# A change to a kernel

A Trainium2 kernel in raw Bass. Each change is traced through the code before it is run; then its result is given, and at the end why.

## The inputs

The reference program's inputs, by name, type and shape:

~~~text
L0_attn_x: float32 [4, 1024, 256]
L0_attn_Wq: float32 [256, 256]
L0_attn_Wk: float32 [256, 16]
L0_attn_Wv: float32 [256, 16]
L0_attn_Wo: float32 [256, 256]
L0_ffn_gate_weight: float32 [32, 256]
L0_ffn_gate_up_proj: float32 [32, 192, 256]
L0_ffn_down_proj: float32 [32, 256, 96]
L0_ffn_similarity: float32 [32, 32]
~~~

## The kernel

This version passes the check below. Parts that the changes do not touch are left out, as marked.

~~~python
from contextlib import ExitStack
import concourse.bass as bass
from concourse import mybir
F32 = mybir.dt.float32
F32R = mybir.dt.float32r
BF16 = mybir.dt.bfloat16
U32 = mybir.dt.uint32
ALU = mybir.AluOpType
ACT = mybir.ActivationFunctionType
AX = mybir.AxisListType
P = 128
B, T, D = 4, 1024, 256
H, HD = 16, 16
KC = D // P
N = B * T
TILES = N // P
CH = 512
HALVES = T // CH
GH = 4
GPB = H // GH
GROUPS = B * GPB
KB = T // P
VW = 32
PARTS = 3
Q_PART = (0, 0, 0, 1, 1, 2)
K_PART = (0, 1, 2, 0, 1, 0)
SROWS = 16 * len(Q_PART)
MROWS = SROWS + PARTS
NEG = -1.0e30
SCALE = float(HD) ** -0.5
E, FF = 32, 96
TOPK, SEL = 8, 4
THRESH = 0.5
QE = 4
QUADS = E // QE
QF = QE * FF
QJ = QF // P
GUW = 2 * KC * QF
WQ = GUW + QJ * D
STAGE = WQ // 3
# ... lines 41 to 46 left out
def max_units():
    units = []
    for qt in range(KB):
        for k0 in range(0, (qt + 1) * P, CH):
            keys = min((qt + 1) * P - k0, CH)
            per = CH // keys
            for h0 in range(0, GH, per):
                units.append([(h, qt, k0, keys, (h - h0) * keys) for h in range(h0, min(h0 + per, GH))])
    return units
STEPS = steps_of_group()
NS = len(STEPS)
# ... lines 58 to 75 stand in the diff
    for s in range(NS):
        for h in range(GH):
            spent += width[s] + P
# ... lines 79 to 85 stand in the diff
    with ExitStack() as ctx:
        q_dram = nc.dram_tensor("q_parts", (PARTS, B, HALVES, GPB, HD, GH, CH), BF16, kind="Internal").ap()
# ... lines 88 to 114 stand in the diff
        v_done = sem("a_v_done")
        p1_done = sem("a_p1_done")
        rest_done = sem("a_rest_done")
        p2_done = sem("a_p2_done")
# ... lines 119 to 121 left out
        stored = [sem(f"a_stored{s}") for s in range(2)]
        STORES = 16 * (2 + PARTS + 1)
        rows = lambda j: P if j < 2 else HD
# ... lines 125 to 141 stand in the diff
                        dst = q_dram[:, bass.ds(b, 1), s, 2 * j:2 * j + 2]
                        sp.dma_start(dst.rearrange("c o g d h t -> (o g d h) c t"), parts[s][:, j]).then_inc(stored[s], 16)
                    for blk, copies in ((0, 3), (3, 2), (5, 1)):
                        dst = k_dram[bass.ds(b, 1), HD * blk:HD * (blk + copies), s * CH:(s + 1) * CH]
                        sp.dma_start(dst.rearrange("o (c d) t -> (o d) c t", d=HD),
                                     parts[s][0:HD, 2, 0:copies, :]).then_inc(stored[s], 16)
# ... lines 148 to 178 stand in the diff
                    for k in range(CH // P):
                        last = nc.tensor.transpose(v_ps[s][:, k * P:(k + 1) * P], kvT[s][:, k * P:(k + 1) * P], ident[:])
                    last.then_inc(v_done, 1)
                for s in range(2):
                    chunk(0, s, False)
                with pe.Fori(1, B) as b:
                    for s in range(2):
# ... lines 186 to 191 stand in the diff
                    act.wait_ge(mm_done, n * 3 + 1)
                    if reused:
                        act.wait_ge(v_done, n - 1)
                        act.wait_ge(rest_done, n * 3 - 5)
                    nc.scalar.copy(kvT[s][0:2 * HD, :], qk_ps[s][2][0:2 * HD, :]).then_inc(kvT_ready, 1)
                    act.wait_ge(kvT_ready, n + 1)
                    if reused:
                        act.wait_ge(stored[s], b * STORES)
                    nc.scalar.copy(parts[s][0:HD, 2, 0, :], kvT[s][0:HD, :]).then_inc(p1_done, 1)
                    for j in range(2):
                        act.wait_ge(mm_done, n * 3 + j + 2)
# ... lines 203 to 209 stand in the diff
                    for s in range(2):
                        chunk(b, s, True)
            @block.vector
            def _(dve):
                for s in range(2):
# ... lines 215 to 239 stand in the diff
                    for s in range(2):
# ... lines 241 to 265 stand in the diff
        mrest = sb("b_mrest", [16, 2, 2, P], F32)
# ... lines 267 to 277 stand in the diff
        o_copied = sem("b_o_copied")
        o_stored = [sem(f"b_o_stored{c}") for c in range(HALVES)]
        ring_ready = sem("b_ring_ready")
        ring_free = sem("b_ring_free")
        mx_ready = sem("b_mx_ready")
        vec_chain = sem("b_vec_chain")
        mrow_ready = sem("b_mrow_ready")
        m_loaded = [sem(f"b_m_loaded{h}") for h in range(2)]
        staged = [sem(f"b_staged{r}") for r in range(2)]
        cut = sem("b_cut")
        share = ring_share()
        def over_groups(eng, first, both, last):
            first(0, 0)
            with eng.Fori(0, GROUPS // 2 - 1) as i:
                both(i * 2 + 1, 1)
                both(i * 2 + 2, 0)
            last(GROUPS - 1, 1)
# ... lines 295 to 321 stand in the diff
                        sp.dma_start(qs[r][SROWS + c:SROWS + c + 1, half], mrow[:, half, c, :]).then_inc(m_loaded[half], 16)
                def store(G, c):
                    sp.wait_ge(o_copied, G * HALVES + c + 1)
                    tiles = CH // P
# ... lines 326 to 337 stand in the diff
                m_rows(1, 1, 0)
                store(0, 0)
                def group(G, r, more_a=True):
                    load_b(G + 1, 1 - r, G - 1)
                    m_rows(G, r, 1)
                    store(G - 1, 1)
                    if more_a:
                        load_a(G + 2, r, G)
                    m_rows(G + 1, 1 - r, 0)
                    store(G, 0)
# ... lines 348 to 353 left out
                with sp.Fori(1, GROUPS // 2 - 1) as i:
                    group(i * 2, 0)
                    group(i * 2 + 1, 1)
# ... lines 357 to 386 stand in the diff
                                                km[r][0:SROWS, k0:k0 + keys], start=True, stop=not diag)
                        if diag:
                            last = nc.tensor.matmul(bank[:, col + keys - P:col + keys], identb[:], maskS[:],
                                                    start=False, stop=True)
                    last.then_inc(ring_ready, 1)
# ... lines 392 to 419 left out
                def group(G, r, more, fresh=False):
                    nxt, u = 1 - r, 0
                    if more:
                        pe.wait_ge(a_loaded[nxt], ((G + 1) // 2 + 1) * LOADS_A)
                    for s in range(NS):
                        for h in range(GH):
                            scores(G, r, s, h)
                            if h == GH - 1:
                                if s >= 1:
# ... lines 429 to 442 stand in the diff
            @block.scalar
            def _(act):
                def group(G, r, fresh):
                    for s, (c, kb) in enumerate(STEPS):
                        o = first_col(c, kb)
                        for h in range(GH):
                            if h == 0 and not (fresh and s < 2):
                                act.wait_ge(pv_done, G * NS + s - 1)
                            x = s * GH + h
                            act.wait_ge(st_ready, G * XS + x + 1)
                            nc.scalar.activation(pr[s % 2][:, h, o:CH], st_ps[x % BANKS][:, o:CH],
                                                 ACT.Exp, scale=SCALE).then_inc(exp_done, 1)
                        if s == KB // HALVES + 1:
                            copy_out(G, 0, fresh)
                        if s == 1 and not fresh:
                            copy_out(G - 1, 1, False)
                def copy_out(G, c, fresh):
                    if not fresh:
                        act.wait_ge(o_stored[c], G * 16)
                    act.wait_ge(pv_done, G * NS + (KB // HALVES if c == 0 else NS))
                    nc.scalar.copy(osb[c][:], pv_ps[c][:]).then_inc(o_copied, 1)
                over_groups(act, lambda G, r: group(G, r, True), lambda G, r: group(G, r, False),
                            lambda G, r: group(G, r, False))
# ... lines 466 to 514 stand in the diff
                    q, part = divmod(j, 3)
                    if part < 2:
                        src = guT[:, q, part * STAGE:(part + 1) * STAGE]
                    else:
                        src = dT[:, q, :]
                    pool.dma_start(stage[r][:], src).then_inc(staged[r], 16)
                fetch(0, 0)
                fetch(1, 1)
                for j in range(PIECES):
# ... lines 524 to 526 left out
                    nc.gpsimd.tensor_copy(w_hi[:, at], stage[r][:]).then_inc(cut, 1)
                    pool.wait_ge(cut, 2 * j + 1)
                    nc.gpsimd.tensor_tensor(w_lo[:, at], stage[r][:], w_hi[:, at].bitcast(F32),
                                            ALU.subtract).then_inc(cut, 1)
                    if j + 2 < PIECES:
# ... lines 532 to 553 stand in the diff
        attn = sb("c_attn", [P, D])
        aT = [sb(f"c_aT{i}", [P, KC, P], F32R) for i in range(2)]
        z = sb("c_z", [P, D])
# ... lines 557 to 561 left out
        top, idx, idxf = sb("c_top", [P, TOPK]), sb("c_idx", [P, TOPK], U32), sb("c_idxf", [P, TOPK])
# ... lines 563 to 574 left out
        xT = [sb(f"c_xT{i}", [P, KC, P], F32R) for i in range(2)]
# ... lines 576 to 583 left out
        ob = sb("c_ob", [P, D])
        g_ps = [ps(f"c_g{r}") for r in range(2)]
# ... lines 586 to 593 stand in the diff
        g_done, u_done = sem("c_g_done"), sem("c_u_done")
        tanh_done = sem("c_tanh_done")
        a_done = sem("c_a_done")
        c_done = sem("c_c_done")
        h_done = sem("c_h_done")
# ... lines 599 to 605 stand in the diff
        aT_hi, aT_lo = sem("c_aT_hi"), sem("c_aT_lo")
        wo_done = sem("c_wo_done")
# ... lines 608 to 626 left out
        chain = sem("c_chain")
        def gu_cols(q, gu, c):
            at = q * WQ + (gu * KC + c) * QF
            return slice(at, at + QF)
        def d_cols(q, j):
            at = q * WQ + GUW + j * D
            return slice(at, at + D)
# ... lines 634 to 651 stand in the diff
                sp.wait_ge(z_done, 1)
                load_x(1)
                with sp.Fori(0, TILES) as t:
# ... lines 655 to 665 left out
            def _(pe):
# ... lines 667 to 682 left out
                def turn(n, q):
                    r = q % 2
                    pe.wait_ge(h_done, n + 1)
                    for j in range(QJ):
                        last = nc.tensor.transpose(hT_ps[r][:, j * P:(j + 1) * P], hh[r][:, j * P:(j + 1) * P], ident[:])
                    last.then_inc(hT_done, 1)
# ... lines 689 to 700 left out
                def turn_outputs(T, first=False):
                    pe.wait_ge(ot_loaded, T * 16 + 16)
                    if not first:
                        pe.wait_ge(simrow_ready, T)
                    for g in range(GPB):
                        last = nc.tensor.transpose(m_ps[:, g * P:(g + 1) * P], ot[:, g, :], ident[:])
                    last.then_inc(oT_done, 1)
# ... lines 708 to 738 left out
                turn(0, 0)
                with pe.Fori(0, TILES) as t:
# ... lines 741 to 756 stand in the diff
                            turn_x1(t + 1)
                        if s == 4:
                            similar(t + 1)
            @block.scalar
            def _(act):
# ... lines 762 to 766 left out
                def high(n, r):
                    act.wait_ge(hT_done, n + 1)
                    nc.scalar.copy(hT[r][0][:], hT_ps[r][:, 0:QF]).then_inc(hi_done, 1)
# ... lines 770 to 793 left out
                with act.Fori(0, TILES) as t:
                    for s in range(QUADS):
                        n = t * QUADS + s + 2
                        tanh(n, s % 2, False)
                        if s == 1:
                            attn_high(t + 1)
# ... lines 800 to 808 stand in the diff
                            exps(t + 1)
                        if s == 4:
# ... lines 811 to 822 stand in the diff
                nc.vector.tensor_tensor(wo[1][:], wo_f[:], wo[0][:].bitcast(F32), ALU.subtract).then_inc(set_up, 1)
                nc.vector.tensor_tensor(gate[1][:], gate_f[:], gate[0][:].bitcast(F32), ALU.subtract).then_inc(set_up, 1)
                nc.vector.copy_predicated(simb[:], ident[:].bitcast(U32), ones[:]).then_inc(set_up, 1)
                nc.vector.memset(coef[:], 0.0).then_inc(set_up, 1)
                dve.wait_ge(set_up, SETUP)
                count = [0]
# ... lines 829 to 854 left out
                def normalise(T):
                    m = m_ps[:].rearrange("p (g h r) -> p g h r", g=GPB, h=GH)
                    dve.wait_ge(oT_done, T + 1)
                    k = link(nc.vector.reciprocal(rsum[:], m[:, :, :, HD]))
                    then(k)
                    nc.vector.tensor_tensor(attn[:].rearrange("p (g h d) -> p g h d", g=GPB, h=GH), m[:, :, :, 0:HD],
                                            rsum[:].unsqueeze(3).to_broadcast([P, GPB, GH, HD]),
                                            ALU.mult).then_inc(attn_ready, 1)
# ... lines 863 to 955 left out
                before = count[0]
                count[0] = 0
                per = CHAIN
                with dve.Fori(0, TILES) as t:
                    base[0] = t * per + before
# ... lines 961 to 966 stand in the diff
                            logits_max(t + 1)
                        if s == 5:
# ... lines 969 to 976 stand in the diff
                            x1_low(t + 1)
                        if s == 3:
# ... lines 979 to 982 left out
                        if s == QUADS - 1:
                            dve.wait_ge(d_done, t * QUADS + QUADS)
# ... lines 985 to 1039 left out
    keys, queries = np.arange(P)[None, :], np.arange(P)[:, None]
# ... lines 1041 to 1067 left out
~~~

## The check

Each version is built for the chip and then run in the instruction-level simulator with its race detector on. The run must end, and the outputs must be finite and agree with the reference within bounds. A version can fail by a data race, a semaphore race, a deadlock, NaN or inf, wrong values, a read of memory that it has not written, or a refusal by the build. The simulator fills memory that was never written with NaN and refuses most reads of bytes that still belong to an earlier tile. The race detector takes semaphore waits and drains, with what follows from them, as order. Queue order serves between TensorE's matmuls and transposes, except in the row-tile case below; on another engine it does not order a compute instruction's write after an earlier compute instruction's read, whatever the distance. It also counts as data races, when nothing orders them, two engines on one PSUM bank and 32-partition quadrant, reads included; two matmuls from different row tiles of one tiling mode into one bank and quadrant; and two Pool instructions in which different Q7 cores both read or both write the same 16 partitions, the cores being counted from each operand's start partition. A wait on an engine's compute instruction covers its earlier compute instructions. Most reads of SBUF or PSUM bytes last written under another tensor's name are refused, padding included.

## Change 1, to the kernel above

~~~diff
--- before.py
+++ after.py
@@ -58,18 +58,25 @@
 XS = NS * GH
 UNITS = max_units()
 UNITS_A = [u for u in UNITS if u[0][1] < KB // 2]
+TURN_B = 1
 A_LAG = 3
-RING_A = len(UNITS_A) + A_LAG
+TURN_A = len(UNITS_A) + A_LAG + 1
 RING = len(UNITS) + 2
 BANKS = 3
 def ring_bank(u):
-    return u % BANKS if u < RING - 1 else 0
-def ring_before(u):
-    if u == 0:
-        return -1
-    if u < BANKS:
-        return u - BANKS - 1
-    return u - BANKS
+    return (TURN_B + 1 if u == TURN_B else u - (u > TURN_B)) % BANKS
+def ring_before(u, first):
+    if u == TURN_B:
+        return TURN_B - 2
+    if u == TURN_B + 2 and not first:
+        return TURN_B
+    return u - BANKS - (TURN_B < u <= TURN_B + BANKS)
+def ring_uses(G, u):
+    if isinstance(G, int) and G == 0:
+        return u - (u > TURN_B)
+    return G * RING - 1 + u
+def unit_of(u):
+    return UNITS[u - (u > TURN_B) - (u > TURN_A)]
 def ring_share():
     width = [CH - first_col(c, kb) for c, kb in STEPS]
     spent, marks = 0.0, {}
@@ -79,7 +86,7 @@
             if h == GH - 1:
                 spent += 4 * width[s - 1]
             marks[s, h] = spent
-    return {k: round((RING - 1) * v / spent) for k, v in marks.items()}
+    return {k: round(RING * v / spent) for k, v in marks.items()}
 def moe_block(
     nc, xT, x, Wq, Wk, Wv, Wo, gateT, guT, dT, sim, ident, iota, rankw, maskS, maskST, out,
 ):
@@ -88,27 +95,89 @@
         k_dram = nc.dram_tensor("k_stack", (B, SROWS, T), BF16, kind="Internal").ap()
         v_dram = nc.dram_tensor("v_ones", (B, P, KB, VW), F32, kind="Internal").ap()
         o_dram = nc.dram_tensor("o_sums", (TILES, P, GPB, P), F32, kind="Internal").ap()
-        project(nc, xT, Wq, Wk, Wv, ident, q_dram, k_dram, v_dram)
         w_hi = ctx.enter_context(nc.sbuf_tensor("w_hi", [P, QUADS * WQ], F32R))
         w_lo = ctx.enter_context(nc.sbuf_tensor("w_lo", [P, QUADS * WQ], F32R))
-        attend(nc, q_dram, k_dram, v_dram, o_dram, guT, dT, w_hi, w_lo, ident, maskS, maskST)
-        experts(nc, o_dram, x, Wo, gateT, sim, ident, iota, rankw, w_hi, w_lo, out)
-def project(nc, xT, Wq, Wk, Wv, ident_d, q_dram, k_dram, v_dram):
+        stacks = ctx.enter_context(ExitStack())
+        ahead = Ahead(nc, ctx, stacks, q_dram, k_dram, v_dram)
+        project(nc, xT, Wq, Wk, Wv, ident, maskS, maskST, q_dram, k_dram, v_dram, w_hi, ahead)
+        attend(nc, o_dram, guT, dT, w_hi, w_lo, Wo, gateT, sim, iota, rankw, ahead)
+        stacks.close()
+        experts(nc, o_dram, x, w_hi, w_lo, out, ahead)
+class Ahead:
+    LOADS_A, LOADS_B = 16 * (PARTS + 1), 16 * (PARTS + 2)
+    CONSTS = 16 * (SEL + 4)
+    def __init__(self, nc, ctx, stacks, q_dram, k_dram, v_dram):
+        sb = lambda name, shape, dt, ctx=ctx: ctx.enter_context(nc.sbuf_tensor(name, shape, dt))
+        sem = lambda name: ctx.enter_context(nc.semaphore(name))
+        self.q_dram, self.k_dram, self.v_dram = q_dram, k_dram, v_dram
+        self.ident = sb("ident", [P, P], F32)
+        self.ident_loaded = sem("ident_loaded")
+        self.simb = sb("c_simb", [P, P], F32)
+        self.iota = sb("c_iota", [P, E], F32)
+        self.rankw = sb("c_rankw", [P, SEL], F32)
+        self.wo_f = sb("c_wo_f", [P, KC, D], F32)
+        self.gate_f = sb("c_gate_f", [P, KC, E], F32)
+        self.ot = sb("c_ot", [P, GPB, P], F32)
+        self.sim_zero = sem("c_sim_zero")
+        self.consts = sem("c_consts")
+        self.ot_loaded = sem("c_ot_loaded")
+        self.masks = sb("b_masks", [P, 2, P], F32, stacks)
+        self.identb = sb("b_identb", [P, P], BF16, stacks)
+        self.maskS = sb("b_maskS", [P, P], BF16, stacks)
+        self.maskST = sb("b_maskST", [P, P], BF16, stacks)
+        self.masks_loaded, self.masks_ready = sem("b_masks_loaded"), sem("b_masks_ready")
+        self.ones_ready = sem("b_ones_ready")
+        self.qs = [sb(f"b_qs{r}", [P, HALVES, GH, CH], BF16, stacks) for r in range(2)]
+        self.km = [sb(f"b_km{r}", [P, T], BF16, stacks) for r in range(2)]
+        self.ks = [sb(f"b_ks{r}", [P, T], BF16, stacks) for r in range(2)]
+        self.vs = [sb(f"b_vs{r}", [P, KB, VW], F32, stacks) for r in range(2)]
+        self.a_loaded = [sem(f"b_a_loaded{r}") for r in range(2)]
+        self.b_loaded = [sem(f"b_b_loaded{r}") for r in range(2)]
+    def load_q(self, sp, G, r, c, done):
+        at = 0
+        for part in range(PARTS):
+            copies = Q_PART.count(part)
+            src = self.q_dram[part, bass.ds(G // GPB, 1), c, bass.ds(G % GPB, 1)].rearrange("o g d h t -> (o g) d (h t)")
+            sp.dma_start(self.qs[r][at:at + HD * copies, c].rearrange("d h t -> d (h t)"),
+                         src.to_broadcast([copies, HD, GH * CH])).then_inc(done, 16)
+            at += HD * copies
+    def load_a(self, sp, G, r):
+        self.load_q(sp, G, r, 0, self.a_loaded[r])
+        sp.dma_start(self.km[r][0:SROWS, :], self.k_dram[bass.ds(G // GPB, 1)].rearrange(
+            "o d t -> (o d) t")).then_inc(self.a_loaded[r], 16)
+    def load_b(self, sp, G, r):
+        self.load_q(sp, G, r, 1, self.b_loaded[r])
+        sp.dma_start(self.ks[r][0:SROWS, :], self.k_dram[bass.ds(G // GPB, 1)].rearrange(
+            "o d t -> (o d) t")).then_inc(self.b_loaded[r], 16)
+        sp.dma_start(self.vs[r][:], self.v_dram[bass.ds(G // GPB, 1)].rearrange(
+            "o p k w -> (o p) k w")).then_inc(self.b_loaded[r], 16)
+    def load_o(self, sp, o_dram, T):
+        sp.dma_start(self.ot[:], o_dram[bass.ds(T, 1)].rearrange("o p g x -> (o p) g x")).then_inc(self.ot_loaded, 16)
+def project(nc, xT, Wq, Wk, Wv, ident_d, maskS_d, maskST_d, q_dram, k_dram, v_dram, w_hi, ahead):
     with ExitStack() as ctx:
         sb = lambda name, shape, dt: ctx.enter_context(nc.sbuf_tensor(name, shape, dt))
         ps = lambda name, shape: ctx.enter_context(nc.psum_tensor(name, shape, F32))
         sem = lambda name: ctx.enter_context(nc.semaphore(name))
-        wq = sb("a_wq", [P, KC, D], F32)
-        wkv = sb("a_wkv", [P, KC, 2 * HD], F32)
-        ident = sb("a_ident", [P, P], F32)
+        w_f = sb("a_w_f", [P, KC, D + 2 * HD], F32)
+        ident, ident_loaded = ahead.ident, ahead.ident_loaded
         kvT = [sb(f"a_kvT{s}", [P, CH], F32) for s in range(2)]
-        xt = [sb(f"a_xt{s}", [P, KC, CH], F32) for s in range(2)]
+        place = lambda tile, at, n: tile[:, at:at + n * CH].rearrange("p (c n) -> p c n", n=CH)
+        WA = KC * (D + 2 * HD)
+        w = [w_hi[:, 4 * KC * CH + i * WA:4 * KC * CH + (i + 1) * WA].rearrange("p (c n) -> p c n", c=KC)
+             for i in range(2)]
+        spare = ahead.qs[1][:].rearrange("p c h n -> p (c h n)").bitcast(F32)
+        xt = [place(spare, s * KC * CH, KC) for s in range(2)]
+        xr = [[place(w_hi, (2 * s + i) * KC * CH, KC) for i in range(2)] for s in range(2)]
         parts = [sb(f"a_parts{s}", [P, 3, PARTS, CH], BF16) for s in range(2)]
-        rest = [sb(f"a_rest{s}", [P, 3, CH], F32) for s in range(2)]
-        vt = [sb(f"a_vt{s}", [P, CH // P, VW], F32) for s in range(2)]
+        rest = [[sb(f"a_rest{j}", [P, CH], F32)[:] for j in range(3)],
+                [ahead.km[1][:].bitcast(F32), ahead.wo_f[:].rearrange("p c n -> p (c n)"),
+                 ahead.ot[:].rearrange("p g n -> p (g n)")]]
+        vt = [ahead.vs[1][:, s * (CH // P):(s + 1) * (CH // P)] for s in range(2)]
         qk_ps = [[ps(f"a_ps{s}{j}", [P, CH]) for j in range(3)] for s in range(2)]
         v_ps = [ps(f"a_psv{s}", [P, CH]) for s in range(2)]
         w_loaded = sem("a_w_loaded")
+        w_cut = sem("a_w_cut")
+        x_cut = sem("a_x_cut")
         xt_loaded = [sem(f"a_xt_loaded{s}") for s in range(2)]
         mm_done = sem("a_mm_done")
         kvT_ready = sem("a_kvT_ready")
@@ -125,17 +194,17 @@
         with nc.Block() as block:
             @block.sync
             def _(sp):
-                sp.dma_start(wq[:], Wq.rearrange("(c p) n -> p c n", p=P)).then_inc(w_loaded, 16)
-                sp.dma_start(wkv[:, :, 0:HD], Wk.rearrange("(c p) n -> p c n", p=P)).then_inc(w_loaded, 16)
-                sp.dma_start(wkv[:, :, HD:], Wv.rearrange("(c p) n -> p c n", p=P)).then_inc(w_loaded, 16)
-                for s in range(2):
-                    sp.dma_start(xt[s][:], xT[:, :, s * CH:(s + 1) * CH]).then_inc(xt_loaded[s], 16)
-                sp.dma_start(ident[:], ident_d).then_inc(w_loaded, 16)
+                for cols, src in ((slice(0, D), Wq), (slice(D, D + HD), Wk), (slice(D + HD, D + 2 * HD), Wv)):
+                    sp.dma_start(w_f[:, :, cols], src.rearrange("(c p) n -> p c n", p=P)).then_inc(w_loaded, 16)
+                sp.dma_start(xt[1][:], xT[:, :, CH:2 * CH]).then_inc(xt_loaded[1], 16)
+                sp.dma_start(ident[:], ident_d).then_inc(ident_loaded, 16)
+                def load_x(n, s):
+                    sp.wait_ge(x_cut, n * 2 - 2)
+                    sp.dma_start(xt[s][:], xT[:, :, bass.ds(n * CH, CH)]).then_inc(xt_loaded[s], 16)
                 def chunk(b, s, more):
                     n = b * 2 + s
                     if more:
-                        sp.wait_ge(mm_done, n * 3 + 3)
-                        sp.dma_start(xt[s][:], xT[:, :, bass.ds(n * CH + 2 * CH, CH)]).then_inc(xt_loaded[s], 16)
+                        load_x(n + 3, 1 - s)
                     sp.wait_ge(p2_done, n * 3 + 3)
                     sp.wait_ge(p3_done, n * 3 + 3)
                     for j in range(2):
@@ -148,31 +217,42 @@
                     sp.wait_ge(vt_ready, n + 1)
                     tiles = CH // P
                     sp.dma_start(v_dram[bass.ds(b, 1), :, s * tiles:(s + 1) * tiles].rearrange("o p k w -> (o p) k w"),
-                                 vt[s][:]).then_inc(stored[s], 16)
-                with sp.Fori(0, B - 1) as b:
+                                 vt[s]).then_inc(stored[s], 16)
+                load_x(2, 0)
+                with sp.Fori(0, B - 2) as b:
                     for s in range(2):
                         chunk(b, s, True)
+                chunk(B - 2, 0, True)
+                chunk(B - 2, 1, False)
+                for i, src in enumerate((maskS_d, maskST_d)):
+                    sp.dma_start(ahead.masks[:, i], src).then_inc(ahead.masks_loaded, 16)
                 for s in range(2):
-                    chunk(B - 1, s, False)
+                    sp.wait_ge(stored[s], STORES)
+                ahead.load_a(sp, 0, 0)
+                ahead.load_b(sp, 0, 0)
+                chunk(B - 1, 0, False)
+                chunk(B - 1, 1, False)
                 for s in range(2):
                     sp.wait_ge(stored[s], B * STORES)
             @block.tensor
             def _(pe):
-                pe.wait_ge(w_loaded, 64)
+                pe.wait_ge(w_cut, 2)
                 def chunk(b, s, reused):
                     n = b * 2 + s
-                    pe.wait_ge(xt_loaded[s], b * 16 + 16)
+                    pe.wait_ge(x_cut, n * 2 + 2)
                     for j in (2, 0, 1):
                         if reused and j == 2:
                             pe.wait_ge(kvT_ready, n - 1)
                         elif reused:
                             pe.wait_ge(rest_done, n * 3 - 6 + 2 + j)
-                        w = wkv[:] if j == 2 else wq[:, :, j * P:(j + 1) * P]
                         m = 2 * HD if j == 2 else P
-                        for c in range(KC):
-                            last = nc.tensor.matmul(qk_ps[s][j][0:m, :], w[:, c, :], xt[s][:, c, :],
-                                                    start=(c == 0), stop=(c == KC - 1))
+                        halves = [(c, a, b) for c in range(KC) for a, b in ((0, 0), (0, 1), (1, 0))]
+                        for i, (c, wi, xi) in enumerate(halves):
+                            last = nc.tensor.matmul(qk_ps[s][j][0:m, :], w[wi][:, c, j * P:j * P + m], xr[s][xi][:, c, :],
+                                                    start=(i == 0), stop=(i == len(halves) - 1))
                         last.then_inc(mm_done, 1)
+                    if not reused and s == 0:
+                        pe.wait_ge(ident_loaded, 16)
                     pe.wait_ge(kvT_ready, n + 1)
                     if reused:
                         pe.wait_ge(vt_ready, n - 1)
@@ -186,6 +266,7 @@
                         chunk(b, s, True)
             @block.scalar
             def _(act):
+                nc.scalar.dma_start(xt[0][:], xT[:, :, 0:CH]).then_inc(xt_loaded[0], 16)
                 act.wait_ge(vt_set, 2)
                 def chunk(b, s, reused):
                     n = b * 2 + s
@@ -203,7 +284,7 @@
                         nc.scalar.copy(parts[s][:, j, 0, :], qk_ps[s][j][:]).then_inc(p1_done, 1)
                     for i, j in enumerate((2, 0, 1)):
                         act.wait_ge(rest_done, n * 3 + i + 1)
-                        nc.scalar.copy(parts[s][0:rows(j), j, 1, :], rest[s][0:rows(j), j, :]).then_inc(p2_done, 1)
+                        nc.scalar.copy(parts[s][0:rows(j), j, 1, :], rest[s][j][0:rows(j), :]).then_inc(p2_done, 1)
                 for s in range(2):
                     chunk(0, s, False)
                 with act.Fori(1, B) as b:
@@ -215,25 +296,50 @@
                     nc.vector.memset(vt[s][:, :, HD + 1:VW], 0.0)
                     nc.vector.memset(vt[s][:, :, HD:HD + 1], 1.0)
                     nc.vector.memset(kvT[s][:], 0.0).then_inc(vt_set, 1)
-                def chunk(b, s, reused):
+                for r in range(2):
+                    nc.vector.memset(ahead.ks[r][SROWS:MROWS, :], 1.0).then_inc(ahead.ones_ready, 1)
+                nc.vector.memset(ahead.simb[:], 0.0).then_inc(ahead.sim_zero, 1)
+                def cut_x(n, s, b):
+                    dve.wait_ge(xt_loaded[s], b * 16 + 16)
+                    nc.vector.tensor_copy(xr[s][0][:], xt[s][:]).then_inc(x_cut, 1)
+                    dve.wait_ge(x_cut, n * 2 + 1)
+                    nc.vector.tensor_tensor(xr[s][1][:], xt[s][:], xr[s][0][:].bitcast(F32),
+                                            ALU.subtract).then_inc(x_cut, 1)
+                def chunk(b, s, reused, more=True):
                     n = b * 2 + s
+                    if more:
+                        if reused or s:
+                            dve.wait_ge(mm_done, n * 3)
+                        cut_x(n + 1, 1 - s, b + s)
                     for i, j in enumerate((2, 0, 1)):
                         if reused:
                             dve.wait_ge(p3_done, n * 3 - 6 + i + 1)
                         dve.wait_ge(p1_done, n * 3 + i + 1)
                         src = kvT[s] if j == 2 else qk_ps[s][j]
-                        nc.vector.tensor_tensor(rest[s][0:rows(j), j, :], src[0:rows(j), :],
+                        nc.vector.tensor_tensor(rest[s][j][0:rows(j), :], src[0:rows(j), :],
                                                 parts[s][0:rows(j), j, 0, :], ALU.subtract).then_inc(rest_done, 1)
                     if reused:
                         dve.wait_ge(stored[s], b * STORES)
                     dve.wait_ge(v_done, n + 1)
                     nc.vector.tensor_copy(vt[s][:, :, 0:HD], v_ps[s][:].rearrange(
                         "p (k d) -> p k d", d=P)[:, :, HD:2 * HD]).then_inc(vt_ready, 1)
+                cut_x(0, 0, 0)
+                dve.wait_ge(w_loaded, 48)
+                nc.vector.tensor_copy(w[0][:], w_f[:]).then_inc(w_cut, 1)
+                dve.wait_ge(w_cut, 1)
+                nc.vector.tensor_tensor(w[1][:], w_f[:], w[0][:].bitcast(F32), ALU.subtract).then_inc(w_cut, 1)
                 for s in range(2):
                     chunk(0, s, False)
-                with dve.Fori(1, B) as b:
+                with dve.Fori(1, B - 1) as b:
                     for s in range(2):
                         chunk(b, s, True)
+                chunk(B - 1, 0, True)
+                chunk(B - 1, 1, True, more=False)
+                dve.wait_ge(ahead.masks_loaded, 32)
+                dve.wait_ge(ident_loaded, 16)
+                nc.vector.tensor_copy(ahead.identb[:], ident[:])
+                nc.vector.tensor_copy(ahead.maskS[:], ahead.masks[:, 0])
+                nc.vector.tensor_copy(ahead.maskST[:], ahead.masks[:, 1]).then_inc(ahead.masks_ready, 1)
             @block.gpsimd
             def _(pool):
                 with pool.Fori(0, B) as b:
@@ -241,25 +347,18 @@
                         n = b * 2 + s
                         for i, j in enumerate((2, 0, 1)):
                             pool.wait_ge(p2_done, n * 3 + i + 1)
-                            nc.gpsimd.tensor_tensor(parts[s][0:rows(j), j, 2, :], rest[s][0:rows(j), j, :],
+                            nc.gpsimd.tensor_tensor(parts[s][0:rows(j), j, 2, :], rest[s][j][0:rows(j), :],
                                                     parts[s][0:rows(j), j, 1, :], ALU.subtract).then_inc(p3_done, 1)
-def attend(nc, q_dram, k_dram, v_dram, o_dram, guT, dT, w_hi, w_lo, ident_d, maskS_d, maskST_d):
+def attend(nc, o_dram, guT, dT, w_hi, w_lo, Wo, gateT, sim, iota, rankw, ahead):
     with ExitStack() as ctx:
         sb = lambda name, shape, dt: ctx.enter_context(nc.sbuf_tensor(name, shape, dt))
         ps = lambda name, shape: ctx.enter_context(nc.psum_tensor(name, shape, F32))
         sem = lambda name: ctx.enter_context(nc.semaphore(name))
-        qs = [sb(f"b_qs{r}", [P, HALVES, GH, CH], BF16) for r in range(2)]
-        km = [sb(f"b_km{r}", [P, T], BF16) for r in range(2)]
-        ks = [sb(f"b_ks{r}", [P, T], BF16) for r in range(2)]
-        vs = [sb(f"b_vs{r}", [P, KB, VW], F32) for r in range(2)]
+        qs, km, ks, vs, ident = ahead.qs, ahead.km, ahead.ks, ahead.vs, ahead.ident
         pr = [sb(f"b_pr{r}", [P, GH, CH], F32) for r in range(2)]
         osb = [sb(f"b_osb{c}", [P, CH], F32) for c in range(HALVES)]
         stage = [sb(f"b_stage{r}", [P, STAGE], F32) for r in range(2)]
-        ident = sb("b_ident", [P, P], F32)
-        masks = sb("b_masks", [P, 2, P], F32)
-        identb = sb("b_identb", [P, P], BF16)
-        maskS = sb("b_maskS", [P, P], BF16)
-        maskST = sb("b_maskST", [P, P], BF16)
+        identb, maskS, maskST = ahead.identb, ahead.maskS, ahead.maskST
         mx = sb("b_mx", [P, 2, GH, GH], F32)
         mx2 = sb("b_mx2", [P, GH, GH], F32)
         mrow = sb("b_mrow", [16, 2, PARTS, P], BF16)
@@ -267,11 +366,7 @@
         st_ps = [ps(f"b_st{r}", [P, CH]) for r in range(BANKS)]
         pv_ps = [ps(f"b_pv{c}", [P, CH]) for c in range(HALVES)]
         ring_ps = [ps(f"b_ring{r}", [P, CH]) for r in range(BANKS)]
-        consts = sem("b_consts")
-        masks_ready = sem("b_masks_ready")
-        a_loaded = [sem(f"b_a_loaded{r}") for r in range(2)]
-        b_loaded = [sem(f"b_b_loaded{r}") for r in range(2)]
-        LOADS_A, LOADS_B = 16 * (PARTS + 1), 16 * (PARTS + 2)
+        a_loaded, b_loaded, LOADS_A, LOADS_B = ahead.a_loaded, ahead.b_loaded, ahead.LOADS_A, ahead.LOADS_B
         st_ready = sem("b_st_ready")
         exp_done = sem("b_exp_done")
         pv_done = sem("b_pv_done")
@@ -295,27 +390,13 @@
         with nc.Block() as block:
             @block.sync
             def _(sp):
-                def load_q(G, r, c, done):
-                    at = 0
-                    for part in range(PARTS):
-                        copies = Q_PART.count(part)
-                        src = q_dram[part, bass.ds(G // GPB, 1), c, bass.ds(G % GPB, 1)].rearrange(
-                            "o g d h t -> (o g) d (h t)")
-                        sp.dma_start(qs[r][at:at + HD * copies, c].rearrange("d h t -> d (h t)"),
-                                     src.to_broadcast([copies, HD, GH * CH])).then_inc(done, 16)
-                        at += HD * copies
                 def load_a(G, r, before):
-                    if before is not None:
-                        sp.wait_ge(ring_ready, before * RING + RING)
-                        sp.wait_ge(st_ready, before * XS + KB // HALVES * GH)
-                    load_q(G, r, 0, a_loaded[r])
-                    sp.dma_start(km[r][0:SROWS, :], k_dram[bass.ds(G // GPB, 1)].rearrange("o d t -> (o d) t")).then_inc(a_loaded[r], 16)
+                    sp.wait_ge(ring_ready, ring_uses(before, RING))
+                    sp.wait_ge(st_ready, before * XS + KB // HALVES * GH)
+                    ahead.load_a(sp, G, r)
                 def load_b(G, r, before):
-                    if before is not None:
-                        sp.wait_ge(pv_done, before * NS + NS)
-                    load_q(G, r, 1, b_loaded[r])
-                    sp.dma_start(ks[r][0:SROWS, :], k_dram[bass.ds(G // GPB, 1)].rearrange("o d t -> (o d) t")).then_inc(b_loaded[r], 16)
-                    sp.dma_start(vs[r][:], v_dram[bass.ds(G // GPB, 1)].rearrange("o p k w -> (o p) k w")).then_inc(b_loaded[r], 16)
+                    sp.wait_ge(pv_done, before * NS + NS)
+                    ahead.load_b(sp, G, r)
                 def m_rows(G, r, half):
                     sp.wait_ge(mrow_ready, G * 2 + half + 1)
                     for c in range(PARTS):
@@ -326,12 +407,8 @@
                     dst = o_dram[bass.ds((G // GPB) * KB + c * tiles, tiles), :, bass.ds(G % GPB, 1)]
                     sp.dma_start(dst.rearrange("t r o x -> r (t o) x"),
                                  osb[c][:].rearrange("r (t x) -> r t x", x=P)).then_inc(o_stored[c], 16)
-                sp.dma_start(ident[:], ident_d).then_inc(consts, 16)
-                sp.dma_start(masks[:, 0], maskS_d).then_inc(consts, 16)
-                sp.dma_start(masks[:, 1], maskST_d).then_inc(consts, 16)
-                for G in range(2):
-                    load_a(G, G, None)
-                    load_b(G, G, None)
+                ahead.load_a(sp, 1, 1)
+                ahead.load_b(sp, 1, 1)
                 m_rows(0, 0, 0)
                 m_rows(0, 0, 1)
                 load_a(2, 0, 0)
@@ -357,30 +434,43 @@
                 group(GROUPS - 2, 0, more_a=False)
                 m_rows(GROUPS - 1, 1, 1)
                 store(GROUPS - 2, 1)
+                sp.wait_ge(ahead.sim_zero, 1)
+                for s in range(SEL):
+                    sp.dma_start(ahead.simb[E * s:E * s + E, E * s:E * s + E], sim).then_inc(ahead.consts, 16)
+                sp.dma_start(ahead.iota[:], iota).then_inc(ahead.consts, 16)
+                sp.dma_start(ahead.rankw[:], rankw).then_inc(ahead.consts, 16)
+                sp.dma_start(ahead.wo_f[:], Wo.rearrange("(c p) n -> p c n", p=P)).then_inc(ahead.consts, 16)
+                sp.dma_start(ahead.gate_f[:], gateT.rearrange("(c p) n -> p c n", p=P)).then_inc(ahead.consts, 16)
+                sp.wait_ge(o_stored[0], 16 * GPB)
+                ahead.load_o(sp, o_dram, 0)
                 store(GROUPS - 1, 0)
                 store(GROUPS - 1, 1)
                 for c in range(HALVES):
                     sp.wait_ge(o_stored[c], 16 * GROUPS)
             @block.tensor
             def _(pe):
-                pe.wait_ge(masks_ready, 5)
+                pe.wait_ge(ahead.masks_ready, 1)
+                pe.wait_ge(ahead.ones_ready, 2)
+                def turn_maxima(bank, half):
+                    nc.tensor.transpose(bank[0:16, 0:P], mx[:, half].rearrange("p h q -> p (h q)"),
+                                        ident[:]).then_inc(ring_ready, 1)
                 def ring_unit(G, r, u):
                     bank = ring_ps[ring_bank(u)]
-                    if not (isinstance(G, int) and G == 0 and u < BANKS):
-                        pe.wait_ge(ring_free, G * RING + ring_before(u) + 1)
-                    if u == len(UNITS_A) + (u > RING_A):
+                    first = isinstance(G, int) and G == 0
+                    before = ring_before(u, first)
+                    if not (first and before < 0):
+                        pe.wait_ge(ring_free, ring_uses(G, before) + 1)
+                    if u == TURN_B:
+                        pe.wait_ge(mx_ready, G)
+                        turn_maxima(bank, 1)
+                        return
+                    if u == TURN_A:
+                        pe.wait_ge(ring_free, ring_uses(G, len(UNITS_A) + 1))
+                        turn_maxima(bank, 0)
+                        return
+                    if u == len(UNITS_A) + 1:
                         pe.wait_ge(b_loaded[r], (G // 2 + 1) * LOADS_B)
-                    if u == RING_A or u == RING - 1:
-                        half = 0 if u == RING_A else 1
-                        if half:
-                            pe.wait_ge(mx_ready, G + 1)
-                        else:
-                            pe.wait_ge(ring_free, G * RING + len(UNITS_A))
-                        nc.tensor.transpose(bank[0:16, 0:P], mx[:, half].rearrange("p h q -> p (h q)"),
-                                            ident[:]).then_inc(ring_ready, 1)
-                        return
-                    unit = UNITS[u if u < RING_A else u - 1]
-                    for h, qt, k0, keys, col in unit:
+                    for h, qt, k0, keys, col in unit_of(u):
                         c, q0 = divmod(qt * P, CH)
                         diag = k0 + keys == (qt + 1) * P
                         last = nc.tensor.matmul(bank[:, col:col + keys], qs[r][0:SROWS, c, h, q0:q0 + P],
@@ -429,14 +519,16 @@
                                     values(G, r, s - 1)
                                 elif not fresh:
                                     values(G - 1, nxt, NS - 1)
-                            if s == 1 and h == 0:
-                                ring_unit(G, r, RING - 1)
-                            while more and (s, h) >= (1, 0) and u < share[s, h]:
+                            if not more and (s, h) == (0, GH - 1):
+                                pe.wait_ge(mx_ready, G + 1)
+                                turn_maxima(ring_ps[0], 1)
+                            while more and u < share[s, h]:
                                 ring_unit(G + 1, nxt, u)
                                 u += 1
                 pe.wait_ge(a_loaded[0], LOADS_A)
-                for u in range(RING - 1):
-                    ring_unit(0, 0, u)
+                for u in range(RING):
+                    if u != TURN_B:
+                        ring_unit(0, 0, u)
                 over_groups(pe, lambda G, r: group(G, r, True, fresh=True), lambda G, r: group(G, r, True),
                             lambda G, r: group(G, r, False))
                 values(GROUPS - 1, 1, NS - 1)
@@ -466,49 +558,46 @@
                 copy_out(GROUPS - 1, 1, False)
             @block.vector
             def _(dve):
-                dve.wait_ge(consts, 48)
-                nc.vector.tensor_copy(identb[:], ident[:]).then_inc(masks_ready, 1)
-                nc.vector.tensor_copy(maskS[:], masks[:, 0]).then_inc(masks_ready, 1)
-                nc.vector.tensor_copy(maskST[:], masks[:, 1]).then_inc(masks_ready, 1)
-                for r in range(2):
-                    nc.vector.memset(ks[r][SROWS:MROWS, :], 1.0).then_inc(masks_ready, 1)
-                def ring_unit(G, u, chain):
+                def cut_maxima(G, half, bank, uses):
+                    chain = G * 4 + half * 2
+                    dve.wait_ge(ring_ready, uses + 1)
+                    if not (isinstance(G, int) and G == 0):
+                        dve.wait_ge(m_loaded[half], G * 16 * PARTS)
+                    neg, rest = mrow[:, half, 0, :], mrest[:, half, 0, :]
+                    nc.vector.tensor_scalar(neg, bank[0:16, 0:P], -1.0, None, ALU.mult).then_inc(vec_chain, 1)
+                    dve.wait_ge(vec_chain, chain + 1)
+                    nc.vector.scalar_tensor_tensor(rest, bank[0:16, 0:P], -1.0, neg, ALU.mult,
+                                                   ALU.subtract).then_inc(ring_free, 1)
+                    dve.wait_ge(ring_free, uses + 1)
+                    nc.vector.tensor_copy(mrow[:, half, 1, :], rest).then_inc(vec_chain, 1)
+                    dve.wait_ge(vec_chain, chain + 2)
+                    nc.vector.tensor_tensor(mrow[:, half, 2, :], rest, mrow[:, half, 1, :],
+                                            ALU.subtract).then_inc(mrow_ready, 1)
+                def ring_unit(G, u):
                     bank = ring_ps[ring_bank(u)]
-                    dve.wait_ge(ring_ready, G * RING + u + 1)
-                    if u == RING_A or u == RING - 1:
-                        half = 0 if u == RING_A else 1
-                        if not (isinstance(G, int) and G == 0):
-                            dve.wait_ge(m_loaded[half], G * 16 * PARTS)
-                        neg, rest = mrow[:, half, 0, :], mrest[:, half, 0, :]
-                        nc.vector.tensor_scalar(neg, bank[0:16, 0:P], -1.0, None, ALU.mult).then_inc(vec_chain, 1)
-                        dve.wait_ge(vec_chain, chain + 1)
-                        nc.vector.scalar_tensor_tensor(rest, bank[0:16, 0:P], -1.0, neg, ALU.mult,
-                                                       ALU.subtract).then_inc(ring_free, 1)
-                        dve.wait_ge(ring_free, G * RING + u + 1)
-                        nc.vector.tensor_copy(mrow[:, half, 1, :], rest).then_inc(vec_chain, 1)
-                        dve.wait_ge(vec_chain, chain + 2)
-                        nc.vector.tensor_tensor(mrow[:, half, 2, :], rest, mrow[:, half, 1, :],
-                                                ALU.subtract).then_inc(mrow_ready, 1)
+                    if u == TURN_B:
+                        cut_maxima(G - 1, 1, bank, ring_uses(G, u))
                         return
-                    unit = UNITS[u if u < RING_A else u - 1]
+                    if u == TURN_A:
+                        cut_maxima(G, 0, bank, ring_uses(G, u))
+                        return
+                    unit = unit_of(u)
                     h0, qt, k0, keys, _ = unit[0]
                     n = len(unit)
                     half, q = divmod(qt, KB // 2)
                     dst = mx2[:, h0:h0 + n, q] if k0 else mx[:, half, h0:h0 + n, q]
+                    dve.wait_ge(ring_ready, ring_uses(G, u) + 1)
                     nc.vector.tensor_reduce(dst, bank[:, 0:n * keys].rearrange("p (n k) -> p n k", k=keys),
                                             AX.X, ALU.max).then_inc(ring_free, 1)
-                def next_group(G, chain):
-                    for u in range(RING - 1):
-                        ring_unit(G, u, chain)
-                    dve.wait_ge(ring_free, G * RING + RING - 1)
+                def maxima(G, first=False):
+                    for u in range(RING):
+                        if not (first and u == TURN_B):
+                            ring_unit(G, u)
+                    dve.wait_ge(ring_free, ring_uses(G, RING))
                     nc.vector.tensor_tensor(mx[:, 1], mx[:, 1], mx2[:], ALU.max).then_inc(mx_ready, 1)
-                next_group(0, 0)
-                def group(G, more):
-                    ring_unit(G, RING - 1, G * 4 + 2)
-                    if more:
-                        next_group(G + 1, G * 4 + 4)
-                over_groups(dve, lambda G, r: group(G, True), lambda G, r: group(G, True),
-                            lambda G, r: group(G, False))
+                maxima(0, True)
+                over_groups(dve, lambda G, r: maxima(G + 1), lambda G, r: maxima(G + 1),
+                            lambda G, r: cut_maxima(G, 1, ring_ps[0], ring_uses(G + 1, 0)))
             @block.gpsimd
             def _(pool):
                 def fetch(j, r):
@@ -532,22 +621,17 @@
                         pool.wait_ge(cut, 2 * j + 2)
                         fetch(j + 2, r)
                 pool.wait_ge(cut, 2 * PIECES)
-def experts(nc, o_dram, x_d, Wo, gateT, sim, ident_d, iota_d, rankw_d, w_hi, w_lo, out_d):
+def experts(nc, o_dram, x_d, w_hi, w_lo, out_d, ahead):
     with ExitStack() as ctx:
         sb = lambda name, shape, dt=F32: ctx.enter_context(nc.sbuf_tensor(name, shape, dt))
         ps = lambda name: ctx.enter_context(nc.psum_tensor(name, [P, CH], F32))
         sem = lambda name: ctx.enter_context(nc.semaphore(name))
-        ident = sb("c_ident", [P, P])
-        iota = sb("c_iota", [P, E])
-        rankw = sb("c_rankw", [P, SEL])
+        ident, iota, rankw, simb, ot = ahead.ident, ahead.iota, ahead.rankw, ahead.simb, ahead.ot
+        wo_f, gate_f = ahead.wo_f, ahead.gate_f
         half_pow = sb("c_half_pow", [P, 1])
         ones = sb("c_ones", [P, P])
-        wo_f = sb("c_wo_f", [P, KC, D])
         wo = [sb(f"c_wo{i}", [P, KC, D], F32R) for i in range(2)]
-        gate_f = sb("c_gate_f", [P, KC, E])
         gate = [sb(f"c_gate{i}", [P, KC, E], F32R) for i in range(2)]
-        simb = sb("c_simb", [P, P])
-        ot = sb("c_ot", [P, GPB, P])
         xt = sb("c_xt", [P, D])
         pace = sb("c_pace", [P, 1])
         rsum = sb("c_rsum", [P, GPB, GH])
@@ -586,8 +670,6 @@
         u_ps = [ps(f"c_u{r}") for r in range(2)]
         hT_ps = [ps(f"c_hTp{r}") for r in range(2)]
         y_ps, m_ps = ps("c_y"), ps("c_m")
-        consts = sem("c_consts")
-        sim_zero = sem("c_sim_zero")
         set_up = sem("c_set_up")
         SETUP = 8
         CHAIN = 26
@@ -599,7 +681,7 @@
         hT_done = sem("c_hT_done")
         hi_done, lo_done = sem("c_hi_done"), sem("c_lo_done")
         d_done = sem("c_d_done")
-        ot_loaded, xt_loaded = sem("c_ot_loaded"), sem("c_xt_loaded")
+        ot_loaded, xt_loaded = ahead.ot_loaded, sem("c_xt_loaded")
         oT_done = sem("c_oT_done")
         attn_ready = sem("c_attn_ready")
         aT_done = sem("c_aT_done")
@@ -634,18 +716,10 @@
         with nc.Block() as block:
             @block.sync
             def _(sp):
-                sp.wait_ge(sim_zero, 1)
-                for s in range(SEL):
-                    sp.dma_start(simb[E * s:E * s + E, E * s:E * s + E], sim).then_inc(consts, 16)
-                for dst, src in ((ident, ident_d), (iota, iota_d), (rankw, rankw_d)):
-                    sp.dma_start(dst[:], src).then_inc(consts, 16)
-                sp.dma_start(wo_f[:], Wo.rearrange("(c p) n -> p c n", p=P)).then_inc(consts, 16)
-                sp.dma_start(gate_f[:], gateT.rearrange("(c p) n -> p c n", p=P)).then_inc(consts, 16)
                 def load_o(T):
-                    sp.dma_start(ot[:], o_dram[bass.ds(T, 1)].rearrange("o p g x -> (o p) g x")).then_inc(ot_loaded, 16)
+                    ahead.load_o(sp, o_dram, T)
                 def load_x(T):
                     sp.dma_start(xt[:], x_d[bass.ds(T * P, P), :]).then_inc(xt_loaded, 16)
-                load_o(0)
                 load_x(0)
                 sp.wait_ge(oT_done, 1)
                 load_o(1)
@@ -741,16 +815,16 @@
                     for s in range(QUADS):
                         n = t * QUADS + s + 2
                         gate_up(n, (s + 2) % QUADS, t + (s + 2) // QUADS, False)
+                        if s == 0:
+                            turn_outputs(t + 1)
                         if s == 1:
                             turn_attn(t + 1)
                         if s == 3:
                             route(t + 1)
+                        turn(n - 1, (s + 1) % QUADS)
                         if s == 4:
                             turn_onehots(t + 1)
-                        turn(n - 1, (s + 1) % QUADS)
                         down(n - 2, s, t)
-                        if s == 0:
-                            turn_outputs(t + 1)
                         if s == 1:
                             project_out(t + 1)
                         if s == 2:
@@ -800,9 +874,9 @@
                         if s == 5:
                             act.wait_ge(u_done, n + 1)
                             rotate(t + 1)
+                        high(n - 1, (s + 1) % 2)
                         if s == 4:
                             onehots_out(t + 1)
-                        high(n - 1, (s + 1) % 2)
                         if s == 2:
                             x1_high(t + 1)
                         if s == 3:
@@ -811,12 +885,11 @@
                             similar_out(t + 1)
             @block.vector
             def _(dve):
-                nc.vector.memset(simb[:], 0.0).then_inc(sim_zero, 1)
                 nc.vector.memset(ones[:], 1.0).then_inc(set_up, 1)
                 nc.vector.memset(half_pow[:], -0.5).then_inc(set_up, 1)
                 nc.vector.memset(pace[:], 0.0).then_inc(y_free, 1)
                 nc.vector.memset(ob[:], 0.0).then_inc(out_stored, 16)
-                dve.wait_ge(consts, 16 * 9)
+                dve.wait_ge(ahead.consts, ahead.CONSTS)
                 nc.vector.tensor_copy(wo[0][:], wo_f[:]).then_inc(set_up, 1)
                 nc.vector.tensor_copy(gate[0][:], gate_f[:]).then_inc(set_up, 1)
                 dve.wait_ge(set_up, 4)
@@ -961,6 +1034,8 @@
                     for s in range(QUADS):
                         n = t * QUADS + s + 2
                         gated(n, s % 2, False)
+                        if s == 0:
+                            normalise(t + 1)
                         if s == 1:
                             attn_low(t + 1)
                         if s == 3:
@@ -969,8 +1044,6 @@
                             k = nearest(t + 1)
                         low(n - 1, (s + 1) % 2)
                         hidden(n, s % 2, False)
-                        if s == 0:
-                            normalise(t + 1)
                         if s == 1:
                             first_norm(t + 1)
                         if s == 2:
~~~

### Trace

1. Hunks, in order.
 - Ring helpers: TURN_B=1, TURN_A, `ring_bank`, `ring_before`, `ring_uses`, `unit_of`, `ring_share`.
 - `moe_block` and class `Ahead`: constants, stacks and their semaphores live across phases; `stacks` is closed before `experts`.
 - `project`: fp32 matmuls become three F32R matmuls from `w_hi`. `xt` lies in `qs[1]`, `vt` in `vs[1]`, `rest[1]` in `km[1]`, `wo_f`, `ot`. New semaphores `w_cut`, `x_cut`. Group 0 and the masks are loaded early.
 - `attend`: half-1 transposes move into the next group's ring; constants and `ot` are loaded at the tail.
 - `experts`: setup DMAs are removed; `turn_outputs`/`normalise` move earlier, `turn_onehots`/`onehots_out` later.

2. Shapes of the aliases. `spare` is 4096 bf16 = 2048 fp32, two `xt` of 1024: fits. `km[1]` is 1024 bf16 = 512 fp32 = CH. `wo_f` is 2*256=512, `ot` 4*128=512. `xr` takes elements 0..4095 of `w_hi`, `w` takes 4096..5247 (WA=576), of 18432. All accesses go through the owning tensor, so the name rule holds.

3. SBUF in bytes.
 - WQ=1536+768=2304, so `w_hi`+`w_lo` = 147456.
 - Kept: 512+512+128+16+2048+256+2048 = 5520.
 - Stacks: 1024+768+16384+4096+4096+2048 = 28416. Sum 181392.
 - `project` adds 2304+4096+18432+6144 = 30976, giving 212368. The Trainium skill gives 224 KiB less 16 KiB = 212992, so 624 bytes remain.
 - `attend` adds 16384+4096+6144+128+64+1536+2048 = 30400, giving 211792. Fits.
 - The `ctx` tensors are all entered before the `stacks` ones, so closing `stacks` is in stack order.

4. Input pipeline. Can `xt` be overwritten early? `load_x(n, s)` waits `x_cut` >= 2n-2. For n=2 that is 2, both cuts of chunk 0. Chunk n loads n+3 after `x_cut` >= 2n+4, the cuts of n+1, the same slot. Chunks 0..3 load 3..6, `chunk(B-2, 0, True)` loads 7, and chunk 5 loads none. `cut_x(n + 1, 1 - s, b + s)` waits for 16(b+s)+16: for n=1, slot 0, 32, its second load. Closed.

5. `xr` reuse. Chunk n of Vector cuts n+1 after `dve.wait_ge(mm_done, n * 3)`, so the matmuls of n-1 are over. They waited `x_cut`, which also covers Vector's own read of the slot. The first two cuts have fresh slots. PE waits 2n+2. The three products write one group with one start. The kv columns are 256:288, matching `w_f`. Dropping lo*lo is a tiny loss.

6. Does `mm_done` >= 3n deadlock? PE chunk n-1 needs `rest_done` at most 3n-6 (Vector chunk n-3), `x_cut` 2n (Vector chunk n-2) and, before it, the transposes of n-2. Those need ACT chunk n-2, whose `stored` wait needs SP chunk n-4. SP chunk n-4 needs `x_cut` 2n-4. All are earlier; no cycle.

7. Early group 0 load. SP waits `stored[s]` >= 96 after issuing chunks 4 and 5. Could later increments meet it? Those stores followed `p3_done`, which followed ACT's wait for `b * STORES` = 192, so 96 is long settled. Batch 3 stores touch other DRAM rows. Group 1 is loaded into the aliased slot 1 only in `attend`, after the block whose SP end waits for all stores. The ones rows 96:99 of `ks` are memset in `project`, and PE waits `ones_ready` 2. The masks wait the full 32, and `masks_ready` on the last copy covers the earlier ones.

8. Ring numbers. Units by qt: 1,2,4,4,5,6,8,8 = 38, 11 of them in A. RING=40, TURN_A=15. Banks for u=0..6: 0,2,1,2,0,1,2; u=37,38,39: 0,1,2. `ring_before`: 0→-3 (37), 1→-1 (39), 2→-2 (38), 3→1, 4→0, 5→2, 6→3. All match. In group 0, u=3 gives -1 and needs no wait. Unit 11, the first of half 1, is u=12, where `b_loaded` is awaited.

9. Counts. Group 0 has 39 uses, later groups 40: `G * RING - 1 + u`. G=1, u=-3 gives 36, and group 0's u=37 is use 36. `ring_uses(0, RING)`=39 is what `load_a` waits for. The last turn uses index 639 on both sides; `mx_ready` >= 16 implies `ring_ps[0]` is free.

10. Maxima. TURN_B of ring G waits `mx_ready` G. Vector waits its `ring_ready` at u=1, before writing `mx[:, 1]` from u=12 or `mx2`; this also orders Vector's writes after its own reads. `mx[:, 0]` is rewritten after `ring_ready` of TURN_A. `vec_chain`: cut(0,0) 1,2; cut(0,1) 3,4; cut(1,0) 5,6. `mrow_ready` keeps its order 2G+half+1.

11. Can the later half-1 turn stall scores? Assuming twelve steps with the usual widths, share at (0,2) is round(40*1920/43008)=2, so TURN_B runs in step 0. SP's `load_b` waits for `values(G-1)` at (0,3), which needs no half-1 rows. `m_rows(G, r, 1)` follows, before step 4 needs it. The last group turns at (0,3). No cycle.

12. Tail loads. `sim_zero` 1 is set in `project`. DMAs: 4+4=8, and CONSTS=128. `load_o(0)` needs groups 0..3, half 0: `o_stored[0]` >= 64. `store(14, 0)` was issued behind ACT's wait for 224, so the wait is settled. `ot` and `wo_f` have no reader left from `project`.

13. `experts` setup. `set_up` increments: two memsets, four weight pieces, `simb`, `coef` = 8. `ident` is already loaded. `ot_loaded` is 16 for tile 0, so `load_o(1)` still follows `oT_done`.

14. Moves. `turn_outputs(t+1)` waits `simrow_ready` t+1, from the previous trip, and a DMA; it does not need `low(n-1)` or `hidden(n)`, so the earlier place adds no cycle. `normalise` overwrites `attn` after `oT_done`, which covers the earlier transposes. The `link` count follows the new order by itself.

15. One-hots. PE now does turn then one-hots, ACT high then one-hots: the same order. `similar` comes later on both. The bodies and the bank they use are left out; no guess is made.

16. Weighing. No printed line fails. The riskiest new access is TURN_B's write to bank 2 between u=39 and u=3; `return TURN_B` for u=3 and the `ring_free` wait close it. The tight space sum and the unseen one-hot bodies are the remaining doubt. The forecast is a pass.

Verdict before the run: it passes the check (chance of passing: 82 in 100).

### Result

The version passed the check.

## Why change 1 passed

A near version was refused by the build:

~~~text
AssertionError: ran out of SBUF while allocating tensor a_rest0 (dt.float32[128, 512]); need 2048B, have 1984B (base=227360, top=229344)
  line 1136, in kernel: moe_block(nc, *args, out)
  line 102, in moe_block: project(nc, xT, Wq, Wk, Wv, ident, maskS, maskST, q_dram, k_dram, v_dram, w_hi, ahead)
  line 170, in project: rest = [[sb(f"a_rest{j}", [P, CH], F32)[:] for j in range(3)],
  line 158, in <lambda>: sb = lambda name, shape, dt: ctx.enter_context(nc.sbuf_tensor(name, shape, dt))
~~~

From that version to this one:

~~~diff
--- before.py
+++ after.py
@@ -160,8 +160,10 @@
         sem = lambda name: ctx.enter_context(nc.semaphore(name))
         w_f = sb("a_w_f", [P, KC, D + 2 * HD], F32)
-        w = [sb(f"a_w{i}", [P, KC, D + 2 * HD], F32R) for i in range(2)]
         ident, ident_loaded = ahead.ident, ahead.ident_loaded
         kvT = [sb(f"a_kvT{s}", [P, CH], F32) for s in range(2)]
         place = lambda tile, at, n: tile[:, at:at + n * CH].rearrange("p (c n) -> p c n", n=CH)
+        WA = KC * (D + 2 * HD)
+        w = [w_hi[:, 4 * KC * CH + i * WA:4 * KC * CH + (i + 1) * WA].rearrange("p (c n) -> p c n", c=KC)
+             for i in range(2)]
         spare = ahead.qs[1][:].rearrange("p c h n -> p (c h n)").bitcast(F32)
         xt = [place(spare, s * KC * CH, KC) for s in range(2)]
@@ -171,5 +173,5 @@
                 [ahead.km[1][:].bitcast(F32), ahead.wo_f[:].rearrange("p c n -> p (c n)"),
                  ahead.ot[:].rearrange("p g n -> p (g n)")]]
-        vt = [sb(f"a_vt{s}", [P, CH // P, VW], F32) for s in range(2)]
+        vt = [ahead.vs[1][:, s * (CH // P):(s + 1) * (CH // P)] for s in range(2)]
         qk_ps = [[ps(f"a_ps{s}{j}", [P, CH]) for j in range(3)] for s in range(2)]
         v_ps = [ps(f"a_psv{s}", [P, CH]) for s in range(2)]
@@ -216,5 +218,5 @@
                     tiles = CH // P
                     sp.dma_start(v_dram[bass.ds(b, 1), :, s * tiles:(s + 1) * tiles].rearrange("o p k w -> (o p) k w"),
-                                 vt[s][:]).then_inc(stored[s], 16)
+                                 vt[s]).then_inc(stored[s], 16)
                 load_x(2, 0)
                 with sp.Fori(0, B - 2) as b:
~~~

The place where the change could most easily have broken is SBUF space in `project`, now that the `Ahead` tensors stay allocated beside it. By shapes, `w_hi`, `w_lo` and the `Ahead` tensors take 181392 bytes per partition. The near version added 2304 (`w_f`), 4608 (`a_w0`, `a_w1`), 4096 (`kvT`) and 18432 (`parts`), 210832 in all. Its message gives base 227360 and top 229344, so 1984 bytes were left. The three `a_rest` tiles and two `a_vt` tiles still needed 7168.

The passing version places `w` in `w_hi[:, 4 * KC * CH + ...]`, which frees 4608 bytes, and `vt` in `ahead.vs[1]`, which removes 1024. After `a_rest` 448 bytes remain. Moving `w` alone would have left the same 448, too few for 1024 of `a_vt` (not run).

The borrowed bytes are safe by the code. `xr` ends at element 4095 of `w_hi`, and `w` takes 4096 to 5247. `w_hi` gets its expert weights, and `vs[1]` its group 1 load, only in `attend`. SP ends the `project` block on `sp.wait_ge(stored[s], B * STORES)`. The early load fills slot 0 only: `ahead.load_b(sp, 0, 0)`.

The limit comes from the message. The Trainium skill's SBUF page gives only about 208 KiB usable.

On a chip. No chip run of this version is shown, and a pass in the simulator leaves that open.

The trace in hindsight. The forecast was right. Step 3, with step 2 for the overlaps, reached the deciding risk. Step 3 is false in "so 624 bytes remain". The message's base exceeds the shape sum by 16528 bytes, and its top is 32 below 224 KiB. The room for shapes is therefore 212816, and 212816 - 212368 = 448. The conclusion that it fits stands. `attend`, at 211792, has 1024 to spare.

Step 11 assumed the left-out step widths; step 15 and part of step 14 rested on left-out bodies. The pass settles those doubts for the simulator's check. The ring numbers of steps 8 and 9 recount correctly.

To carry over. When a change keeps a later phase's tensors allocated through an earlier one, sum each phase in bytes with a margin for the allocator's own overhead, and check that every borrowed region is disjoint and is refilled only after its last use.
